# A change to a kernel

A Trainium2 kernel in raw Bass. Each change is traced through the code before it is run; then its result is given, and at the end why.

## The inputs

From the reference program:

~~~python
kernel_name = 'mk_flamingo_gated_d2_seqx_r8_3d5a85'
~~~

The reference program's inputs, by name, type and shape:

~~~text
x: float32 [4, 512, 128]
ctx_1024: float32 [4, 77, 128]
g_xattn: float32 [2]
g_ffn: float32 [2]
L0_xattn_ln_l_w: float32 [128]
L0_xattn_ln_l_b: float32 [128]
L0_xattn_ln_c_w: float32 [128]
L0_xattn_ln_c_b: float32 [128]
L0_xattn_Wq: float32 [128, 1024]
L0_xattn_Wkv: float32 [128, 2048]
L0_xattn_Wo: float32 [1024, 128]
L0_xattn_bo: float32 [128]
L0_ffn_gate_w: float32 [16, 128]
L0_ffn_gate_b: float32 [16]
L0_ffn_We1: float32 [16, 128, 64]
L0_ffn_be1: float32 [16, 64]
L0_ffn_We2: float32 [16, 64, 128]
L0_ffn_be2: float32 [16, 128]
L0_ffn_We3: float32 [16, 128, 64]
L0_ffn_be3: float32 [16, 64]
L0_ffn_ws1: float32 [128, 128]
L0_ffn_bs1: float32 [128]
L0_ffn_ws2: float32 [128, 128]
L0_ffn_bs2: float32 [128]
L0_ffn_ws3: float32 [128, 128]
L0_ffn_bs3: float32 [128]
L1_ffn_Wg: float32 [128, 8]
L1_ffn_alpha: float32 [8]
L1_ffn_ln_w: float32 [8, 128]
L1_ffn_ln_b: float32 [8, 128]
L1_ffn_fc1_w: float32 [8, 128, 512]
L1_ffn_fc1_b: float32 [8, 512]
L1_ffn_fc2_w: float32 [8, 512, 128]
L1_ffn_fc2_b: float32 [8, 128]
~~~

## The kernel

This version passes the check below. Parts that the changes do not touch are left out, as marked.

~~~python
from contextlib import ExitStack
import concourse.bass as bass
from concourse import mybir
ALU = mybir.AluOpType
ACT = mybir.ActivationFunctionType
AX = mybir.AxisListType
F32 = mybir.dt.float32
U32 = mybir.dt.uint32
F32R = mybir.dt.float32r
P = 128
B, N, D = 4, 512, 128
S = 77
# ... lines 13 to 17 left out
E1, F1 = 8, 512
# ... lines 19 to 43 left out
def build(nc, a, out, stage=9):
    ctx = ExitStack()
    with ctx:
# ... lines 47 to 50 left out
        def part(name, region, words, shape):
            return nc.alloc_sbuf_tensor_at(name, shape, F32R, offset=at[region] + 4 * words)
        def sem(name):
            return ctx.enter_context(nc.semaphore(name))
# ... lines 55 to 58 left out
        T2 = sb("T2", [P, W, P])
# ... lines 60 to 63 left out
        ident = sb("ident", [P, P])
# ... lines 65 to 88 left out
        fc1 = R2[:, 0:E1 * F1].rearrange("p (e f) -> p e f", e=E1)
        fc2 = R1[:, 0:4096].rearrange("p (e f d) -> p e f d", e=E1, f=4)
# ... lines 91 to 109 left out
        def r4(shape_free, dt=F32, parts=P):
# ... lines 111 to 119 left out
            if len(shape_free) > 1:
                v = v.rearrange(f"p ({names}) -> p {names}", **{f"a{k}": q for k, q in enumerate(shape_free)})
            return v
        pr = r4([W, E0])
        scr = r4([W, E0])
        t4 = r4([9, W * 4])
        beat = r4([W, 4, 4])
        beat2 = r4([W, 4, 4])
        top = r4([W, 8])
        topi = r4([W, 8], U32)
        topf = r4([W, 8])
        oh1 = r4([W, E0])
        oh2 = r4([W, E0])
        comb = r4([W, E0])
        small = r4([6, W])
        low = sb("low", [P, 4, 4])
        iota_e = sb("iota_e", [P, E0])
        from_last = sb("from_last", [P, E1])
        def rounded(name, shape):
            return sb(name + "_words", shape), part(name, name + "_words", 0, shape)
        combT_words, combT = rounded("combT", [P, N * B])
        sel0_words, sel0 = rounded("sel0", [P, E0 // 2, P])
        sel1_words, sel1 = rounded("sel1", [P, E1, P])
        be2_hi_words, be2_hi = rounded("be2_hi", [P, D])
        be2_lo_words, be2_lo = rounded("be2_lo", [P, D])
        Av = A[:, :, :].rearrange("p b n -> p (b n)")
        def slots(region, lo, n):
            return region[:, lo:lo + n * N].rearrange("p (s n) -> p s n", s=n)
        silu = slots(Av, 0, 3)
        glu = slots(Av, 3 * N, 3)
        A_hi = part("A_hi", "R1", 0, [P, B, HS])
        A_lo = part("A_lo", "A", 0, [P, B, HS])
        latb_lo = part("latb_lo", "Y", 0, [P, B, P])
        latb = Y[:, B:2 * B, :]
        glu_hi = part("glu_hi", "A", 6 * N, [P, 3, N])
        glu_lo = part("glu_lo", "R4", 0, [P, 3, N])
        we1_hi = part("we1_hi", "R3", 0, [P, E0, F0])
        we3_hi = part("we3_hi", "R3", E0 * F0, [P, E0, F0])
        we2_hi = part("we2_hi", "R3", 2 * E0 * F0, [P, E0 // 2, D])
        ws1_hi, ws2_hi, ws3_hi = (part(f"ws{k + 1}_hi", "R3", 3 * E0 * F0 + k * D, [P, D]) for k in range(3))
        we1_lo, we3_lo = (part(f"{k}_lo", k, 0, [P, E0, F0]) for k in ("we1", "we3"))
        we2_lo = part("we2_lo", "we2", 0, [P, E0 // 2, D])
# ... lines 162 to 167 stand in the diff
        fc2_lo = part("fc2_lo", "R1", 0, [P, E1, 4, D])
        x1_hi = part("x1_hi", "Y", 0, [P, W, P])
        x1_lo = part("x1_lo", "Y2", 0, [P, W, P])
        gelu = slots(R3, 0, 4)
        yt = slots(R3, 4 * N, 2)
        cbs = slots(R3, 6 * N, 2)
        gelu_hi = part("gelu_hi", "R4", 0, [P, 4, N])
        gelu_lo = part("gelu_lo", "R4", 4 * N, [P, 4, N])
        b1c = sb("b1c", [P, E1 * 4])
        R3o = [0]
        def r3(*shape_free, parts=P):
            n = 1
            for q in shape_free:
                n *= q
            v = R3[0:parts, R3o[0]:R3o[0] + n]
            R3o[0] += n
            if len(shape_free) > 1:
                names = " ".join(f"a{k}" for k in range(len(shape_free)))
                v = v.rearrange(f"p ({names}) -> p {names}", **{f"a{k}": q for k, q in enumerate(shape_free)})
            return v
        Dt = r3(NR, ROWW)
        mh = r3(NR, ROWW)
        du = r3(NR, CW)
        codes = r3(64)
        rows_up = r3(S + 1)
        rows_down = r3(S + 1)
        picked = r3(2, ROWW)
        found = r3(64)
        bb2 = r3(2 * W)
        R4o[0] = 0
        Rh = r4([NR + 1, ROWW + 1])
        Dsk = r4([NR, ROWW])
        V = r4([NR, ROWW])
        cand = r4([2 * CW + 2])
        won = r4([2 * CW + 2])
        mirror = r4([ROWW])
        cross = r4([12, 1])
        bbS = r4([B, 2, 2, G16])
        R4o[0] = 8 * N
        same, pick1, pick2, rest, comb1 = (r4([W, E1]) for _ in range(5))
        best1, best2, first1, first2, gap, half_tanh, share1, share2, ratio = (r4([W]) for _ in range(9))
# ... lines 209 to 212 left out
        unskew = du.rearrange("p t w -> p (t w)")[:, 0:(NR + 1) * G16].rearrange("p (i c) -> p i c", c=G16)
        def strided(ap, off, *dims):
            return bass.AP(ap.tensor, ap.offset + off, [list(ap.ap[0])] + [list(d) for d in dims])
        jj1 = sb("jj1", [P, CW])
        jj2 = sb("jj2", [P, ROWW])
        keys = sb("keys", [P, 2 * CW + 2])
        own_chunk = sb("own_chunk", [P, G16])
        one_row = sb("one_row", [P, W])
        steps_w = sb("steps_w", [P, ROWW])
        pc = sb("pc", [P, 24])
        (pl, is_down, is_up, m16, kc, m15, sgn, cc, c64a, c64b, sgn2, k64, gbase, ubase, first, block_last, off, hB, last_col,
         q0, q1, c64e) = (pc[:, n:n + 1] for n in range(22))
        jrow = sb("jrow", [S, N])
        vcol = sb("vcol", [S, 2, B])
        Mb = R3[0:S, 0:4 * N].rearrange("p (b n) -> p b n", b=B)
        away = R4[0:S, 0:4 * N].rearrange("p (b n) -> p b n", b=B)
        span = sb("span", [S, 2, B])
        aligned = T1[:, :, :].rearrange("p w n -> p (w n)")
        vq = sb("vq", [S, 4, B])
        vd = sb("vd", [S, 2, B])
        PS = ctx.enter_context(nc.psum_tensor("PS", [P, 8, 512], F32))
        def bank(k, n=512, parts=P, lo=0):
            return PS[0:parts, k, lo:lo + n]
        in_x, in_ctx, in_rows, in_wkv, in_wq, in_wo, in_small, in_e0, in_fc1, in_fc2 = map(sem, [
            "in_x", "in_ctx", "in_rows", "in_wkv", "in_wq", "in_wo", "in_small", "in_e0", "in_fc1", "in_fc2"])
        const0, consts, sel_ready, dve_consts = map(sem, ["const0", "consts", "sel_ready", "dve_consts"])
        ln_math, ln_var, ln_sqrt, ln_shift, ln_dve, ln_act = map(sem, [
            "ln_math", "ln_var", "ln_sqrt", "ln_shift", "ln_dve", "ln_act"])
        t_done, t_evac = map(sem, ["t_done", "t_evac"])
        blocks_done, blocks_act, blocks_dve = map(sem, ["blocks_done", "blocks_act", "blocks_dve"])
        prep_done, prep_act, prep_dve, misc_act, misc_dve = map(sem, [
            "prep_done", "prep_act", "prep_dve", "misc_act", "misc_dve"])
        lat_slot, b_slot, score_done, exp_done, softmax_step, pt_done, pt_free, pv_done, pv_free = map(sem, [
            "lat_slot", "b_slot", "score_done", "exp_done", "softmax_step", "pt_done", "pt_free", "pv_done", "pv_free"])
        logits_done, route, route_exp, combT_done, comb_hi, comb_lo = map(sem, [
            "logits_done", "route", "route_exp", "combT_done", "comb_hi", "comb_lo"])
        in_ln_c, ln_c_done, ln_c_out = map(sem, ["in_ln_c", "ln_c_done", "ln_c_out"])
        be2_split = sem("be2_split")
        b1_done, b1_out, fc1_scaled = map(sem, ["b1_done", "b1_out", "fc1_scaled"])
        up0, silu0, glu0, cb0, scaled0, glu_hi_done, glu_lo_done, down0, acc0 = map(sem, [
# ... lines 253 to 259 stand in the diff
        dtw_init, row_done, pre_done = map(sem, ["dtw_init", "row_done", "pre_done"])
        bb_step, bb_done, bbT_done, bbT_out, dtw_consts = map(sem, [
            "bb_step", "bb_done", "bbT_done", "bbT_out", "dtw_consts"])
        cross_step, choice_step, marked, passed, unskewed = map(sem, [
            "cross_step", "choice_step", "marked", "passed", "unskewed"])
        back, vcol_done, mask_done, al_done = map(sem, ["back", "vcol_done", "mask_done", "al_done"])
        up1, gelu1, cb1, cbs1, gelu_hi_done, gelu_lo_done, down1, y1_used, acc1 = map(sem, [
            "up1", "gelu1", "cb1", "cbs1", "gelu_hi_done", "gelu_lo_done", "down1", "y1_used", "acc1"])
        al_out, al_turned = map(sem, ["al_out", "al_turned"])
        t_hi = sem("t_hi")
        stored = sem("stored")
        T_LAT, T_X1, T_E0, T_X2, T_E1, T_OUT = range(6)
        block = ctx.enter_context(nc.Block())
        xv = a["x"].rearrange("b (c w) d -> (b c) w d", w=W)
        ov = out.rearrange("b (c w) d -> (b c) w d", w=W)
        N_ROWS_DMA = len(COL) + 1
# ... lines 276 to 282 stand in the diff
            lo, hi = COST_BANKS[k]
            return bank(2 + k, (hi - lo) * S).rearrange("p (w i) -> p w i", i=S)
        def cost_rows_down(k):
            lo, hi = COST_BANKS[k]
            return strided(bank(2 + k), S - 1, [S, hi - lo], [-1, NR])
        def cost_out(k):
            lo, hi = COST_BANKS[k]
            return Dt[:, :, lo:hi].rearrange("p i w -> p w i")
        def token_blocks(eng_copy, g):
            src = bank(g % 2).rearrange("p (w b k h) -> p w b k h", w=4, b=B, h=2)
            ins = None
            for h in range(2):
                eng_copy(strided(Av, (16 * h + 4 * g) * P, [P, 4], [C, B], [1, G16]), src[:, :, :, :, h])
                ins = eng_copy(strided(Av, (31 - 16 * h - 4 * g) * P + G16, [-P, 4], [C, B], [1, G16]),
                               src[:, :, :, :, h])
            return ins
        def skewed(c, up):
            p0 = c if up else 2 * G16 - 1 - c
            n = (NR - c) * ROWW
            dst, src = (q.rearrange("p t w -> p (t w)") for q in (Dsk, Dt))
            def part_of(ap, word):
                row = list(ap.ap[0])[0]
                return bass.AP(ap.tensor, ap.offset + p0 * row + word, [[2 * G16 * row, B], [1, n]])
            return part_of(dst, c * ROWW), part_of(src, 0)
        B_GROUPS = [range(0, 4), range(4, 8), range(8, 10)]
        PT_BANKS = [0, 1, 7]
        COMB_BANKS = [2, 5, 6, 7]
        LN_CTX, LN_LAT, LN_E0, LN_DTW, LN_G1 = range(5)
        LN_BY_ACT = [w for w in range(W) if w % 3 == 1]
        LN_BY_DVE = [w for w in range(W) if w % 3 != 1]
        def ln_wait(eng, k, w=W - 1):
            if k == LN_LAT:
                eng.wait_ge(ln_dve, B + w + 1)
                return
            eng.wait_ge(ln_dve, B + W + len(LN_BY_DVE) * (k - LN_E0) + sum(q <= w for q in LN_BY_DVE))
            if w > 0:
                eng.wait_ge(ln_act, len(LN_BY_ACT) * (k - LN_E0) + sum(q <= w for q in LN_BY_ACT))
        SPLIT0 = [(w[:, :], w_hi[:, :], w_lo[:, :])
                  for w, w_hi, w_lo in ((ws1, ws1_hi, ws1_lo), (ws3, ws3_hi, ws3_lo), (ws2, ws2_hi, ws2_lo))]
        SPLIT0 += [(w[:, :, :], w_hi[:, :, :], w_lo[:, :, :])
                   for w, w_hi, w_lo in ((we1, we1_hi, we1_lo), (we3, we3_hi, we3_lo), (we2, we2_hi, we2_lo))]
# ... lines 324 to 344 left out
        def _(sp):
            sp.dma_start(cn[:, :, :], a["ctx_1024"].rearrange("b s d -> s b d")).then_inc(in_ctx, 16)
            for k, name in enumerate(("L0_xattn_ln_c_w", "L0_xattn_ln_c_b")):
# ... lines 348 to 377 left out
            sp.dma_start(fc1, a["L1_ffn_fc1_w"].rearrange("e d f -> d e f")).then_inc(in_fc1, 16)
            sp.dma_start(fc2, a["L1_ffn_fc2_w"].rearrange("e (f i) d -> i e f d", i=P)).then_inc(in_fc2, 16)
# ... lines 380 to 388 left out
        def _(g):
            g.memset(ident[:, :], 0.0).then_inc(const0, 1)
# ... lines 391 to 393 left out
            g.affine_select(out=ident[:, :], in_=ident[:, :], compare_op=ALU.not_equal, fill=1.0, base=0,
# ... lines 395 to 420 left out
            def lat_copy(n, b, j):
# ... lines 422 to 425 left out
                g.tensor_tensor(latb_lo[:, j, :], latb[:, j, :], latb_hi[:, j, :].bitcast(F32), ALU.subtract
# ... lines 427 to 430 left out
            def A_low(b):
                g.wait_ge(A_hi_done, b + 1)
                g.tensor_tensor(A_lo[:, b, :], A[:, b, :], A_hi[:, b, :].bitcast(F32), ALU.subtract).then_inc(A_lo_done, 1)
# ... lines 434 to 458 left out
            for n, (w, w_hi, w_lo) in enumerate(SPLIT0):
                g.wait_ge(w0_hi, n + 1)
                g.tensor_tensor(w_lo, w, w_hi.bitcast(F32), ALU.subtract).then_inc(w0_lo, 1)
            for k in range(4):
# ... lines 463 to 465 left out
                g.tensor_tensor(x0_lo[:, r, :], T1[:, r, :], x0_hi[:, r, :].bitcast(F32), ALU.subtract).then_inc(x0_lo_done, 1)
            g.wait_ge(be2_split, 2)
            g.wait_ge(sel_ready, 9)
            g.tensor_tensor(be2_lo[0:E0, :], be2[0:E0, :], be2_hi[0:E0, :].bitcast(F32), ALU.subtract).then_inc(be2_split, 1)
# ... lines 470 to 494 left out
            made(g.tensor_scalar(sgn2, is_down, -4.0, 2.0, ALU.mult, ALU.add))
            made(g.tensor_scalar(off, is_down, 2.0 * N + 2.0, 0.0, ALU.mult, ALU.add))
            all_made()
            made(g.tensor_tensor(kc, pl, m16, ALU.add))
            made(g.tensor_scalar(hB, is_up, 4096.0, 0.0, ALU.mult, ALU.add))
            made(g.tensor_scalar(q0, is_up, 0.25, 0.0, ALU.mult, ALU.add))
            made(g.tensor_scalar(q1, is_down, 0.25, 0.0, ALU.mult, ALU.add))
            all_made()
            made(g.tensor_tensor(cc, kc, sgn, ALU.mult))
            made(g.tensor_scalar(k64, kc, 64.0, 0.5, ALU.mult, ALU.add))
            all_made()
            made(g.tensor_tensor(cc, cc, m15, ALU.add))
            made(g.tensor_scalar(gbase, is_down, 64.0, k64, ALU.mult, ALU.add))
            made(g.tensor_scalar(ubase, is_down, 62.0, k64, ALU.mult, ALU.add))
            all_made()
            made(g.tensor_scalar(c64b, cc, 64.0, 2.0, ALU.mult, ALU.add))
            made(g.tensor_scalar(c64a, cc, 64.0, 1.0, ALU.mult, ALU.add))
            made(g.tensor_scalar(c64e, cc, 64.0, 64.0, ALU.mult, ALU.add))
            made(g.tensor_scalar(first, cc, 0.0, BIG, ALU.is_gt, ALU.mult))
            made(g.tensor_scalar(block_last, cc, G16 - 1.0, BIG, ALU.is_equal, ALU.mult))
            made(g.tensor_scalar(keys[:, 2 * CW + 1:2 * CW + 2], gbase, 1.0, 0.0, ALU.mult, ALU.add))
            made(g.tensor_scalar(gbase, gbase, 1.0, 0.5, ALU.mult, ALU.add))
            made(g.tensor_scalar(ubase, ubase, 1.0, 1.5, ALU.mult, ALU.add))
            all_made()
            made(g.tensor_scalar(jj2[:, 0:CW], steps_w[:, 0:CW], 2.0, c64b, ALU.mult, ALU.add))
            made(g.tensor_scalar(jj1[:, :], steps_w[:, 0:CW], 2.0, c64a, ALU.mult, ALU.add))
            made(g.tensor_scalar(jj2[:, CW:ROWW], block_last, 1.0, -1.0, ALU.mult, ALU.add))
            made(g.tensor_scalar(keys[:, 0:ROWW], steps_w[:, :], sgn2, gbase, ALU.mult, ALU.add))
            made(g.tensor_scalar(keys[:, ROWW:2 * CW + 1], steps_w[:, 0:CW], sgn2, ubase, ALU.mult, ALU.add))
            made(g.tensor_scalar(own_chunk[:, :], steps_w[:, 0:G16], cc, 1.0, ALU.is_equal, ALU.mult))
            made(g.tensor_scalar(one_row[:, :], steps_w[:, 0:W], kc, 1.0, ALU.is_equal, ALU.mult))
            all_made()
            made(g.tensor_tensor(keys[:, CW:ROWW], keys[:, CW:ROWW], q0, ALU.add))
            made(g.tensor_tensor(keys[:, 0:1], keys[:, 0:1], q1, ALU.add))
            assert dc[0] == N_DTW_CONSTS, dc[0]
            g.wait_ge(ln_dve, B + W + len(LN_BY_DVE) * (LN_DTW - LN_E0) + 1)
            var, rstd = lnw[:, 5, :], lnw[:, 10, :]
            g.tensor_tensor(bb2[:, 0:W], var, rstd, ALU.mult).then_inc(bb_step, 1)
            g.wait_ge(bb_step, 1)
            g.tensor_tensor(bb2[:, 0:W], bb2[:, 0:W], rstd, ALU.mult).then_inc(bb_step, 1)
            g.wait_ge(bb_step, 2)
# ... lines 536 to 558 stand in the diff
            v.sem_inc(glu0, 3)
            v.sem_inc(gelu_lo_done, 4)
            v.sem_inc(y1_used, 2)
            def col(name, k=0):
                return cols[:, COL[name] + k:COL[name] + k + 1]
            m = [0]
            def ln_step(ins):
                ins.then_inc(ln_math, 1)
                m[0] += 1
            def ln_so_far():
                v.wait_ge(ln_math, m[0])
            def ln_statistics(k, src, n, ready, forms, parts=P):
                for w in range(n):
                    ready(w)
                    ins = v.bn_stats(stats[0:parts, w, :], src[:, w, :])
                ln_step(ins)
                ln_so_far()
                q = lnw[0:parts, :, 0:n]
                st = stats[0:parts, 0:n, :]
                v.tensor_tensor(q[:, 1, :], st[:, :, 1], st[:, :, 4], ALU.subtract)
                v.tensor_tensor(q[:, 0, :], st[:, :, 1], st[:, :, 4], ALU.add)
                ln_step(v.tensor_tensor(q[:, 2, :], st[:, :, 2], st[:, :, 5], ALU.add))
                ln_so_far()
                ln_step(v.scalar_tensor_tensor(out=q[:, 4, :], in0=q[:, 1, :], scalar=0.25, in1=q[:, 1, :],
                                               op0=ALU.mult, op1=ALU.mult))
                v.tensor_scalar(q[:, 3, :], q[:, 0, :], 0.5, None, ALU.mult)
                ln_so_far()
                ln_step(v.scalar_tensor_tensor(out=q[:, 5, :], in0=q[:, 2, :], scalar=1.0 / D, in1=q[:, 4, :],
                                               op0=ALU.mult, op1=ALU.add))
                ln_so_far()
                f = len(forms)
                for i, (scale, shift) in enumerate(forms):
                    ins = v.tensor_scalar(q[:, 6 + i, :], q[:, 5, :], scale, shift, ALU.mult, ALU.add)
                ins.then_inc(ln_var, 1)
                var, root, rstd = q[:, 6:6 + f, :], q[:, 8:8 + f, :], q[:, 10:10 + f, :]
                v.wait_ge(ln_sqrt, k + 1)
                ln_step(v.reciprocal(rstd, root))
                ln_so_far()
                ln_step(v.scalar_tensor_tensor(out=root, in0=rstd, scalar=-0.5, in1=var, op0=ALU.mult, op1=ALU.mult))
                ln_so_far()
# ... lines 599 to 602 left out
            def ln_apply(src, dst, ws, i=0, parts=P):
# ... lines 604 to 606 left out
                for w in ws:
                    v.tensor_scalar(dst[:, w, :], src[:, w, :], lnw[0:parts, 3, w:w + 1],
                                    lnw[0:parts, 10 + i, w:w + 1], ALU.subtract, ALU.mult).then_inc(ln_dve, 1)
            ONE_NORM = [(1.0, EPS)]
            TWO_NORMS = [(1.0 + EPS, EPS * EPS)]
            def add_back(k, groups=range(4)):
                for g in groups:
                    v.wait_ge(t_done, 4 * k + g + 1)
# ... lines 615 to 623 left out
            for g in range(4):
                v.wait_ge(t_done, 4 * T_LAT + g + 1)
# ... lines 626 to 645 left out
            def attention(b, last):
# ... lines 647 to 652 left out
                v.tensor_scalar(T2[:, :, bass.ds(b * C, C)], bank(6).rearrange("p (w c) -> p w c", w=W),
# ... lines 654 to 689 left out
            def comb_low_group(order, g, k, n):
                v.wait_ge(comb_hi, order + 1)
                r = slice(N * g, N * g + N)
                v.tensor_tensor(combT[LO:LO + n, r], bank(k, parts=n), combT[0:n, r].bitcast(F32), ALU.subtract
                                ).then_inc(comb_lo, 1)
            def comb_low(layer, n):
                for g, k in enumerate(COMB_BANKS):
# ... lines 697 to 705 left out
            did(v.tensor_tensor(scr, lg, per_token(small[:, 0, :], E0), ALU.subtract))
# ... lines 707 to 757 left out
            def block0(b, last):
                for u in range(9):
# ... lines 760 to 766 left out
                    v.tensor_tensor(glu_lo[:, u % 3, :], glu[:, u % 3, :], glu_hi[:, u % 3, :].bitcast(F32),
                                    ALU.subtract).then_inc(glu_lo_done, 1)
# ... lines 769 to 773 left out
            def last_block_added(w):
                if w == 0:
                    add_back(T_X2, range(3))
                if w == 12:
                    add_back(T_X2, [3])
                v.wait_ge(t_evac, 4 * T_X2 + w // 4 + 1)
# ... lines 780 to 831 left out
            def rises(n):
                lo, hi = CHOICE[n]
                v.tensor_tensor(rise[:, lo:hi, 0:CW], V[:, lo:hi, 1:ROWW], V[:, lo:hi, 0:CW], ALU.subtract
# ... lines 835 to 912 left out
            for n, t in enumerate(range(NR - 1, -1, -1)):
# ... lines 914 to 939 left out
            v.tensor_tensor(vd[:, :, :], vd[:, :, :], down, ALU.subtract).then_inc(vcol_out, 1)
# ... lines 941 to 943 left out
            v.scalar_tensor_tensor(out=span[:, 0, :], in0=vcol[:, 0, :], scalar=-1.0, in1=vcol[:, 1, :],
                                   op0=ALU.mult, op1=ALU.subtract).then_inc(vcol_out, 1)
            v.tensor_tensor(span[:, 1, :], vcol[:, 1, :], vcol[:, 0, :], ALU.subtract).then_inc(vcol_out, 1)
            v.wait_ge(vcol_out, 6)
            for b in range(B):
                v.wait_ge(away_done, b + 1)
                v.tensor_scalar(Mb[:, b, :], away[:, b, :], span[:, 1, b:b + 1], None, ALU.is_le).then_inc(mask_done, 1)
# ... lines 951 to 960 left out
            high_halves(T_E1, T2, x1_hi)
            def gelu_low(b, u):
                n = 32 * b + u
                v.wait_ge(gelu_hi_done, n + 1)
                v.tensor_tensor(gelu_lo[:, u % 4, :], gelu[:, u % 4, :], gelu_hi[:, u % 4, :].bitcast(F32),
                                ALU.subtract).then_inc(gelu_lo_done, 1)
# ... lines 967 to 1000 left out
            did(v.tensor_tensor(gap, best1, best2, ALU.subtract))
# ... lines 1002 to 1055 left out
            def block_out(g):
                v.wait_ge(t_done, 4 * T_OUT + g + 1)
# ... lines 1058 to 1067 left out
        def _(s):
# ... lines 1069 to 1093 left out
            s.activation(ln_c[:, :], bank(6, 2), ACT.Copy).then_inc(ln_c_out, 1)
            for n in range(N_PREP):
                if BY_ACT[n]:
                    s.wait_ge(prep_done, n + 1)
                    if n == I_CT:
                        s.activation(cT[:, :, :], bank(2 + n % 4, B * S).rearrange("p (b s) -> p b s", b=B), ACT.Copy,
# ... lines 1100 to 1104 left out
                    else:
                        prep_out(n, lambda o, i: s.activation(o, i, ACT.Copy)).then_inc(prep_act, 1)
# ... lines 1107 to 1109 left out
                if n >= I_BT and n < I_B and (n - I_BT) % 3 == 2 and b < B:
# ... lines 1111 to 1113 left out
                    s.activation(A_hi[:, b, :], A[:, b, :], ACT.Copy).then_inc(A_hi_done, 1)
# ... lines 1115 to 1120 left out
            def exps(n, jj):
                s.wait_ge(pt_done, 3 * n + 3)
                h0 = 0
                for k, nh in enumerate(SCORE_HEADS):
# ... lines 1125 to 1128 left out
            def weights_out(n, b, j):
                for g in range(3):
# ... lines 1131 to 1135 left out
                    if g < 2:
                        s.activation(PT[:, k0:k0 + 4, P * j:P * j + P], src, ACT.Copy).then_inc(pt_free, 1)
                    else:
                        s.activation(PT[:, 8, P * j:P * j + P], src[:, 0, :], ACT.Copy)
                        s.activation(PT[0:KC[9], 9, P * j:P * j + P], src[0:KC[9], 1, :], ACT.Copy).then_inc(pt_free, 1)
# ... lines 1141 to 1150 left out
            def t_copy(k, dst):
                for g in range(4):
                    s.wait_ge(t_done, 4 * k + g + 1)
                    s.activation(dst[:, 4 * g:4 * g + 4, :], bank(g % 2).rearrange("p (w n) -> p w n", w=4),
                                 ACT.Copy).then_inc(t_evac, 1)
            s.wait_ge(in_e0, 16 * 8)
            for w, w_hi, _ in SPLIT0:
                s.activation(w_hi, w, ACT.Copy).then_inc(w0_hi, 1)
            s.wait_ge(sel_ready, 9)
            for k in (0, LO):
                s.activation(be2_hi[k:k + E0, :], be2[k:k + E0, :], ACT.Copy).then_inc(be2_split, 1)
# ... lines 1162 to 1164 left out
            def comb_high_group(order, g, k, n):
                s.wait_ge(combT_done, order + 1)
                s.activation(combT[0:n, N * g:N * g + N], bank(k, parts=n), ACT.Copy).then_inc(comb_hi, 1)
            def comb_high(layer, n):
                for g, k in enumerate(COMB_BANKS):
# ... lines 1170 to 1180 left out
            def glu_high(b, u):
# ... lines 1182 to 1187 left out
                s.activation(glu_hi[:, u % 3, :], glu[:, u % 3, :], ACT.Copy).then_inc(glu_hi_done, 1)
            def block0(b, last):
# ... lines 1190 to 1196 left out
                s.activation(T2[:, bass.ds(4 * b, 4), :], bank(6).rearrange("p (w n) -> p w n", w=4), ACT.Identity,
# ... lines 1198 to 1205 left out
            with s.Fori(0, B - 1) as b:
                block0(b, False)
            block0(B - 1, True)
            bring(ACT.Sqrt)
            ln_root(LN_DTW)
            ln_apply(LN_DTW, X, Y)
            def half(g):
                s.wait_ge(blocks_done, g + 1)
                token_blocks(lambda o, i: s.activation(o, i, ACT.Copy), g).then_inc(blocks_act, 1)
            half(0)
            s.wait_ge(bbT_done, 1)
            bbT = bank(7, P, lo=256).rearrange("p (b k h) -> p b h k", b=B, h=2)
            s.activation(bbS[:, :, :, 0, :], bbT, ACT.Copy, scale=is_up)
            for h in range(2):
                ins = s.activation(bbS[:, :, h, 1, :], bbT[:, :, 1 - h, :], ACT.Copy, scale=is_down)
            ins.then_inc(bbT_out, 1)
            half(2)
            def rows_up_to(k):
                s.wait_ge(cost_mm, k + 1)
                s.activation(cost_out(k), cost_bank(k)[:, :, 0:NR], ACT.Copy, scale=is_up).then_inc(cost_up, 1)
            def root(k):
                lo, hi = COST_BANKS[k]
                s.wait_ge(cost_down, k + 1)
                s.activation(Dt[:, :, lo:hi], Dt[:, :, lo:hi], ACT.Sqrt).then_inc(cost_sqrt, 1)
            rows_up_to(0)
            for k in range(1, len(COST_BANKS)):
                rows_up_to(k)
                root(k - 1)
            root(len(COST_BANKS) - 1)
            s.wait_ge(dtw_init, 1)
            s.wait_ge(cost_sqrt, len(COST_BANKS))
            for c in range(G16):
                s.dma_start(*skewed(c, False)).then_inc(skew[c], 16)
            s.wait_ge(b1_done, 1)
            for e in range(E1):
                s.activation(fc1[:, e, :], fc1[:, e, :], ACT.Copy, scale=cols[:, COL["ln_w"] + e:COL["ln_w"] + e + 1]
                             ).then_inc(fc1_scaled, 1)
            for e in range(E1):
                s.wait_ge(fc1_scaled, e + 1)
                s.activation(fc1_hi[:, e, :], fc1[:, e, :], ACT.Copy).then_inc(fc_hi, 1)
# ... lines 1246 to 1251 stand in the diff
            for b in range(B):
                s.wait_ge(al_done, b + 1)
                s.activation(aligned[:, N * b:N * b + N], bank(3 + b), ACT.Copy).then_inc(al_out, 1)
            bring(ACT.Sqrt)
            ln_root(LN_G1, 2)
            ln_apply(LN_G1, X, Y2, 1)
            t_copy(T_E1, T2)
            bring(ACT.Gelu_apprx_tanh)
            def gelu_unit(b, u):
                n = 32 * b + u
                s.wait_ge(up1, n + 1)
                s.wait_ge(gelu_lo_done, n + 1)
                s.activation(gelu[:, u % 4, :], bank(u % 4), ACT.Gelu_apprx_tanh, bias=b1c[:, u:u + 1]).then_inc(gelu1, 1)
            def gelu_high(b, u):
                n = 32 * b + u
                s.wait_ge(gelu1, n + 5)
                s.wait_ge(down1, n + 1)
                s.activation(gelu_hi[:, u % 4, :], gelu[:, u % 4, :], ACT.Copy).then_inc(gelu_hi_done, 1)
            s.wait_ge(b1_out, 1)
            for u in range(32):
                gelu_unit(0, u)
                gelu_high(0, u)
                if u == 1:
                    s.wait_ge(route, R_COMB0 + R_GAP1)
                    s.activation(half_tanh, gap, ACT.Tanh, scale=0.5).then_inc(route_exp, 1)
                if u == 6:
                    comb_high_group(4, 0, 7, E1)
                if u - 1 in COMB_AT:
                    g = COMB_AT[u - 1]
                    comb_high_group(4 + g, g, 6 + ((u - 1) // 4 + 1) % 2, E1)
            with s.Fori(1, B) as b:
                for u in range(32):
                    gelu_unit(b, u)
                    gelu_high(b, u)
        @block.tensor
        def _(pe):
            pe.sem_inc(pt_done, 12)
            pe.sem_inc(pv_done, 1)
            pe.sem_inc(down0, 3)
            pe.sem_inc(down1, 4)
            def t_set(k, src, ready, after=None):
                for g in range(4):
# ... lines 1294 to 1296 left out
                    for w in range(4 * g, 4 * g + 4):
                        ready(w)
                        ins = pe.transpose(bank(g % 2, P, lo=P * (w % 4)), src[:, w, :], ident[:, :])
                    ins.then_inc(t_done, 1)
# ... lines 1301 to 1304 left out
            def warm(n, k=7):
                for _ in range(n):
                    pe.matmul(bank(k, P), ident[:, :], ident[:, :], start=True, stop=True)
# ... lines 1308 to 1317 left out
            def transpose_comb_group(src, g, k, n):
                for q in range(4):
                    ins = pe.transpose(bank(k, P, n, P * q), src[:, 4 * g + q, 0:n], ident[:, :])
# ... lines 1321 to 1334 left out
            for b in range(B):
                ins = pe.transpose(bank(2, S, lo=S * b), cn[:, b, :], ident[0:S, 0:S])
            ins.then_inc(prep_done, 1)
            pe.wait_ge(in_ln_c, 32)
            pe.transpose(bank(6, 2), ln_c_rows[:, :], ident[0:2, 0:2]).then_inc(ln_c_done, 1)
            pe.wait_ge(ln_dve, B)
            for b in range(B):
                ins = pe.transpose(bank(3, S, lo=S * b), cln[:, b, :], ident[0:S, 0:S])
# ... lines 1343 to 1349 left out
            for g in range(2):
                k = item(I_WQ + g)
                for q in range(4):
                    ins = pe.transpose(bank(k, P, lo=P * q), wq[:, P * (4 * g + q):P * (4 * g + q + 1)], ident[:, :])
# ... lines 1354 to 1356 left out
            pe.transpose(bank(k, NROWS), rows[:, :], ident[0:NROWS, 0:NROWS])
            pe.transpose(bank(k, E0, lo=NROWS), gate_rows[:, :], ident[0:E0, 0:E0]).then_inc(prep_done, 1)
# ... lines 1359 to 1373 left out
            for b in range(B):
                for g, ks in enumerate(B_GROUPS):
                    k = item(I_B + 3 * b + g)
                    for q in ks:
                        ins = pe.transpose(bank(k, P, KC[q], P * (q % 4)), BT[:, b, P * q:P * q + KC[q]], ident[:, :])
                    ins.then_inc(prep_done, 1)
            have(N_PREP - 1)
            def split_product(dst, w_hi, w_lo, x_hi, x_lo, start=True, stop=True, before_last=None):
                pe.matmul(dst, w_lo, x_hi, start=start, stop=False)
                pe.matmul(dst, w_hi, x_lo, start=False, stop=False)
                if before_last is not None:
                    pe.wait_ge(*before_last)
                return pe.matmul(dst, w_hi, x_hi, start=False, stop=stop)
            def scores(n, b, jj):
                pe.wait_ge(lat_slot, n + 1)
                h0 = 0
                for k, nh in enumerate(SCORE_HEADS):
# ... lines 1391 to 1400 left out
            def transpose_weights(n, j):
                pe.wait_ge(softmax_step, 4 * n + 4)
                for g, ks in enumerate(B_GROUPS):
                    pe.wait_ge(pt_free, 3 * n + g + 1)
                    for q in ks:
                        ins = pe.transpose(bank(PT_BANKS[g], P, KC[q], P * (q % 4)),
                                           Et[:, j, P * q:P * q + KC[q]], ident[:, :])
                    ins.then_inc(pt_done, 1)
            def attention(b, last):
# ... lines 1410 to 1416 left out
                for q, kc in enumerate(KC):
# ... lines 1418 to 1427 left out
            t_set(T_X1, T2, lambda w: None)
# ... lines 1429 to 1441 left out
            def block0(b, last):
                cols_b = bass.ds(b * N, N)
                for u in range(9):
# ... lines 1445 to 1447 left out
                    if u == 0:
                        pe.wait_ge(comb_lo, 4)
# ... lines 1450 to 1469 left out
            for g, k in enumerate(COMB_BANKS):
                transpose_comb_group(comb, g, k, E0)
            pe.wait_ge(comb_lo, 2)
# ... lines 1473 to 1478 left out
            t_set(T_X2, T2, lambda w: pe.wait_ge(acc0, 2 + w // 4))
# ... lines 1480 to 1488 left out
                context_squares(k)
            for g in range(4):
                if g < 2:
                    pe.wait_ge(t_evac, 4 * T_X2 + g + 3)
                else:
                    pe.wait_ge(blocks_act if g == 2 else blocks_dve, 1)
                for w in range(4 * g, 4 * g + 4):
                    ln_wait(pe, LN_DTW, w)
                    ins = pe.transpose(bank(g % 2, P, lo=P * (w % 4)), Y[:, w, :], ident[:, :])
                ins.then_inc(blocks_done, 1)
                if g == 1:
                    pe.wait_ge(bb_done, 1)
                    for b in range(B):
                        ins = pe.matmul(PS[C * b:C * b + C, 7, 256:256 + P], bb2, ident[:, :], start=True, stop=True)
                    ins.then_inc(bbT_done, 1)
            pe.wait_ge(bbT_out, 1)
            context_squares(5)
            pe.wait_ge(dtw_consts, N_DTW_CONSTS)
            for k, (lo, hi) in enumerate(COST_BANKS):
                for h in range(2):
                    w0, w1 = max(lo, W * h), min(hi, W * h + W)
                    if w0 >= w1:
                        continue
                    for b in range(B):
                        pe.matmul(PS[C * b:C * b + C, 2 + k, S * (w0 - lo):S * (w1 - lo)],
                                  bbS[C * b:C * b + C, b, h, :, :].rearrange("p d k -> p (d k)"),
                                  one_row[C * b:C * b + C, w0 - W * h:w1 - W * h].unsqueeze(2).to_broadcast(
                                      [C, w1 - w0, S]),
                                  start=False, stop=False)
            pe.wait_ge(blocks_act, 2)
            pe.wait_ge(blocks_dve, 2)
            for k, (lo, hi) in enumerate(COST_BANKS):
                for w in range(lo, hi):
                    for b in range(B):
                        ins = pe.matmul(PS[C * b:C * b + C, 2 + k, S * (w - lo):S * (w - lo) + S],
                                        TQ[:, w, C * b:C * b + C], cT[:, b, :], start=False, stop=(w == hi - 1))
                ins.then_inc(cost_mm, 1)
            pe.wait_ge(in_fc1, 16)
            for e in range(E1):
                for f in range(4):
# ... lines 1529 to 1534 stand in the diff
            by_side = ident[:, :].rearrange("p (b d k) -> p b d k", b=B, d=2)
            for n, (x, d) in enumerate(((rows_up[:, 0:S], 0), (rows_down[:, 0:S], 1),
                                        (rows_up[:, 1:S + 1], 0), (rows_down[:, 1:S + 1], 1))):
                ins = pe.matmul(bank(2, B * G16, S, lo=B * G16 * n).rearrange("p (b k) -> p b k", b=B), x,
                                by_side[:, :, d, :], start=True, stop=True)
            ins.then_inc(vcol_done, 1)
# ... lines 1541 to 1546 stand in the diff
            for k in range(4):
                if k > 1:
                    pe.wait_ge(al_used, k - 1)
                for w in range(4 * k, 4 * k + 4):
                    tokens = aligned.rearrange("p (n w) -> p w n", w=W)[:, w, :]
                    ins = pe.transpose(bank(k % 2, P, lo=P * (w % 4)), tokens, ident[:, :])
                ins.then_inc(al_turned, 1)
            warm(48)
            t_set(T_E1, Y2, normed(LN_G1), logits(T_E1, T2, wg1[:, :], E1))
            pe.wait_ge(x1_lo_done, 1)
            def up_unit1(b, u, before_last=None):
# ... lines 1558 to 1565 stand in the diff
                split_product(bank(u % 4), fc1_hi[:, e, f], fc1_lo[:, e, f], x_hi, x_lo, before_last=before_last
                              ).then_inc(up1, 1)
            def transpose_out(g):
                pe.wait_ge(gelu1, 32 * B + g + 1)
                for w in range(4 * g, 4 * g + 4):
                    ins = pe.transpose(bank(g, P, lo=P * (w % 4)), T1[:, w, :], ident[:, :])
                ins.then_inc(t_done, 1)
            def spread(b, e):
                pe.matmul(bank(6 + e % 2), sel1[:, e, :], combT[:, bass.ds(b * N, N)],
                          start=True, stop=True).then_inc(cb1, 1)
            def block1(b, first=False, last=False):
                for u in range(32):
                    e, f = u // 4, u % 4
                    if last and u > 29:
                        transpose_out(u - 30)
                    free = (y1_used, E1 * b + e + 1) if f == 0 else None
                    if not (last and u > 29):
                        up_unit1(b, u + 2, free)
                    if first and u == 5:
# ... lines 1585 to 1590 stand in the diff
                    if first and u in COMB_AT:
                        pe.wait_ge(cbs1, e)
                        transpose_comb_group(comb1, COMB_AT[u], 6 + (e + 1) % 2, E1)
                    if f == 0 and not (first and e < 2):
                        if first and u - 3 in COMB_AT:
                            pe.wait_ge(comb_lo, 4 + COMB_AT[u - 3] + 1)
                        spread(b, e)
                    pe.wait_ge(gelu_lo_done, 32 * b + u + 5)
                    split_product(bank(4 + e % 2), fc2_hi[:, e, f, :], fc2_lo[:, e, f, :], gelu_hi[:, f, :],
                                  gelu_lo[:, f, :], start=(f == 0), stop=(f == 3)).then_inc(down1, 1)
            pe.wait_ge(t_evac, 4 * T_E1 + 3)
            pe.wait_ge(t_hi, 4 + 3)
            up_unit1(0, 0)
            pe.wait_ge(t_evac, 4 * T_E1 + 4)
# ... lines 1605 to 1611 stand in the diff
            transpose_out(2)
            pe.wait_ge(acc1, 7 * B)
            transpose_out(3)
_INS = ["x", "ctx_1024", "g_xattn", "g_ffn",
        "L0_xattn_ln_l_w", "L0_xattn_ln_l_b", "L0_xattn_ln_c_w", "L0_xattn_ln_c_b", "L0_xattn_Wq", "L0_xattn_Wkv",
        "L0_xattn_Wo", "L0_xattn_bo", "L0_ffn_gate_w", "L0_ffn_gate_b", "L0_ffn_We1", "L0_ffn_be1", "L0_ffn_We2",
        "L0_ffn_be2", "L0_ffn_We3", "L0_ffn_be3", "L0_ffn_ws1", "L0_ffn_bs1", "L0_ffn_ws2", "L0_ffn_bs2",
        "L0_ffn_ws3", "L0_ffn_bs3", "L1_ffn_Wg", "L1_ffn_alpha", "L1_ffn_ln_w", "L1_ffn_ln_b", "L1_ffn_fc1_w",
        "L1_ffn_fc1_b", "L1_ffn_fc2_w", "L1_ffn_fc2_b"]
def kernel(**inputs):
    import numpy as _np
    import concourse.bacc as _bacc
    from concourse import mybir as _mybir
    from concourse.bass_utils import run_bass_kernel_spmd as _run
    nc = _bacc.Bacc("TRN2", target_bir_lowering=False, num_devices=1)
    arrays, args = {}, {}
    for name in _INS:
        v = _np.ascontiguousarray(inputs[name])
        arrays[f"in_{name}"] = v
        args[name] = nc.dram_tensor(f"in_{name}", v.shape, _mybir.dt.from_np(v.dtype), kind="ExternalInput").ap()
    out = nc.dram_tensor("out_0", (B, N, D), F32, kind="ExternalOutput").ap()
    build(nc, args, out)
    r = _run(nc, [arrays], core_ids=[0])
    return r.results[0]["out_0"]
~~~

## The check

Each version is built for the chip and then run in the instruction-level simulator with its race detector on. The run must end, and the outputs must be finite and agree with the reference within bounds. A version can fail by a data race, a semaphore race, a deadlock, NaN or inf, wrong values, a read of memory that it has not written, or a refusal by the build. The simulator fills memory that was never written with NaN and refuses most reads of bytes that still belong to an earlier tile.

## Change 1, to the kernel above

~~~diff
--- before.py
+++ after.py
@@ -162,6 +162,7 @@
         ws1_lo, ws2_lo, ws3_lo = (part(f"{k}_lo", k, 0, [P, D]) for k in ("ws1", "ws2", "ws3"))
         x0_hi = part("x0_hi", "Bc", 0, [P, W, P])
         x0_lo = part("x0_lo", "Bc", W * P, [P, W, P])
+        minus_one = part("minus_one", "T2", 0, [P, P])
         fc1_hi = part("fc1_hi", "A", 0, [P, E1, F1])
         fc2_hi = part("fc2_hi", "Bc", 0, [P, E1, 4, D])
         fc1_lo = part("fc1_lo", "R2", 0, [P, E1, F1])
@@ -253,7 +254,8 @@
             "up0", "silu0", "glu0", "cb0", "scaled0", "glu_hi_done", "glu_lo_done", "down0", "acc0"])
         A_hi_done, A_lo_done, lat_part = map(sem, ["A_hi_done", "A_lo_done", "lat_part"])
         w0_hi, w0_lo, x0_lo_done = map(sem, ["w0_hi", "w0_lo", "x0_lo_done"])
-        fc_hi, fc_lo, x1_lo_done = map(sem, ["fc_hi", "fc_lo", "x1_lo_done"])
+        fc_hi, fc_rest, fc_lo, x1_lo_done = map(sem, ["fc_hi", "fc_rest", "fc_lo", "x1_lo_done"])
+        minus_ready = sem("minus_ready")
         cost_mm, cost_up, cost_down, cost_sqrt = map(sem, ["cost_mm", "cost_up", "cost_down", "cost_sqrt"])
         al_used, vcol_out, away_done = map(sem, ["al_used", "vcol_out", "away_done"])
         skew = [sem(f"skew{c}") for c in range(G16)]
@@ -276,7 +278,8 @@
         N_SMALL = 5
         N_CONSTS = 1 + 4
         N_DTW_CONSTS = 40
-        EARLY = 4
+        FC_WORDS = [(fc1[:, e, :], fc1_hi[:, e, :], fc1_lo[:, e, :]) for e in range(E1)]
+        FC_WORDS += [tuple(q[:, e, :, :].rearrange("p f d -> p (f d)") for q in (fc2, fc2_hi, fc2_lo)) for e in range(E1)]
         COMB_AT = {13: 1, 17: 2, 21: 3}
         COST_BANKS = [(0, 6), (6, 12), (12, 18), (18, 24), (24, 30), (30, 32)]
         def cost_bank(k):
@@ -536,23 +539,13 @@
             g.tensor_scalar(bb2[:, 0:W], bb2[:, 0:W], float(D), 0.0, ALU.mult, ALU.add).then_inc(bb_step, 1)
             g.wait_ge(bb_step, 3)
             g.tensor_copy(bb2[:, W:2 * W], strided(bb2, W - 1, [-1, W])).then_inc(bb_done, 1)
-            def weights_low(e):
-                g.wait_ge(fc_hi, e + 1)
-                g.tensor_tensor(fc1_lo[:, e, :], fc1[:, e, :], fc1_hi[:, e, :].bitcast(F32), ALU.subtract).then_inc(fc_lo, 1)
-                g.wait_ge(fc_hi, E1 + e + 1)
-                g.tensor_tensor(fc2_lo[:, e, :, :], fc2[:, e, :, :], fc2_hi[:, e, :, :].bitcast(F32),
-                                ALU.subtract).then_inc(fc_lo, 1)
-            g.wait_ge(mask_done, B)
-            for e in range(EARLY):
-                weights_low(e)
+            g.wait_ge(t_done, 4 * T_X2 + 4)
+            g.tensor_scalar(minus_one[:, :], ident[:, :], -1.0, 0.0, ALU.mult, ALU.add).then_inc(minus_ready, 1)
             for k in range(4):
                 r = slice(4 * k, 4 * k + 4)
                 g.wait_ge(t_evac, 4 * T_E1 + k + 1)
                 g.wait_ge(t_hi, 4 + k + 1)
                 g.tensor_tensor(x1_lo[:, r, :], T2[:, r, :], x1_hi[:, r, :].bitcast(F32), ALU.subtract).then_inc(x1_lo_done, 1)
-            g.wait_ge(comb_lo, 5)
-            for e in range(EARLY, E1):
-                weights_low(e)
         @block.vector
         def _(v):
             v.sem_inc(pv_free, 1)
@@ -1246,6 +1239,9 @@
             s.wait_ge(in_fc2, 16)
             for e in range(E1):
                 s.activation(fc2_hi[:, e, :, :], fc2[:, e, :, :], ACT.Copy).then_inc(fc_hi, 1)
+            for m, (_, _, w_lo) in enumerate(FC_WORDS):
+                s.wait_ge(fc_rest, m + 1)
+                s.activation(w_lo, bank(3 + m % 4), ACT.Copy).then_inc(fc_lo, 1)
             for b in range(B):
                 s.wait_ge(vcol_out, 6)
                 s.activation(away[:, b, :], jrow[:, :], ACT.Abs, bias=span[:, 0, b:b + 1]).then_inc(away_done, 1)
@@ -1529,6 +1525,13 @@
                     ins = pe.matmul(bank(1, 1, lo=4 * e + f), fc1[:, e, P * f:P * f + P],
                                     cols[:, COL["ln_b"] + e:COL["ln_b"] + e + 1], start=True, stop=True)
             ins.then_inc(b1_done, 1)
+            pe.wait_ge(minus_ready, 1)
+            for m, (w, w_hi, _) in enumerate(FC_WORDS):
+                pe.wait_ge(fc_hi, m + 1)
+                if m >= 4:
+                    pe.wait_ge(fc_lo, m - 3)
+                pe.matmul(bank(3 + m % 4), ident[:, :], w, start=True, stop=False)
+                pe.matmul(bank(3 + m % 4), minus_one[:, :], w_hi, start=False, stop=True).then_inc(fc_rest, 1)
             pe.wait_ge(back, NR - 7)
             warm(24)
             pe.wait_ge(unskewed, 3)
@@ -1541,6 +1544,8 @@
             warm(20)
             for b in range(B):
                 pe.wait_ge(mask_done, b + 1)
+                if b == 0:
+                    pe.wait_ge(fc_lo, 2 * E1)
                 pe.matmul(bank(3 + b), cn[:, b, :], Mb[:, b, :], start=True, stop=True).then_inc(al_done, 1)
             pe.wait_ge(al_out, B)
             pe.wait_ge(b1_out, 1)
@@ -1558,8 +1563,6 @@
                 n = 32 * b + u
                 if u > 31:
                     b, u = b + 1, u - 32
-                if u % 4 == 0:
-                    pe.wait_ge(fc_lo, 2 * (u // 4) + 2)
                 e, f = u // 4, slice(P * (u % 4), P * (u % 4) + P)
                 x_hi, x_lo = (q[:, bass.ds(4 * b, 4), :].rearrange("p w n -> p (w n)") for q in (x1_hi, x1_lo))
                 pe.wait_ge(gelu1, n + 1)
@@ -1585,6 +1588,7 @@
                         pe.wait_ge(route, R_COMB0 + R_L1)
                         transpose_comb_group(comb1, 0, 7, E1)
                     if first and u == 7:
+                        pe.wait_ge(x1_lo_done, 4)
                         pe.wait_ge(comb_lo, 5)
                         spread(0, 0)
                         spread(0, 1)
@@ -1605,7 +1609,6 @@
             pe.wait_ge(t_hi, 4 + 4)
             up_unit1(0, 1)
             block1(0, first=True)
-            pe.wait_ge(x1_lo_done, 4)
             with pe.Fori(1, B - 1) as b:
                 block1(b)
             block1(B - 1, last=True)
~~~

### Trace

1. The diff, in order.
 - `minus_one`: an F32R view [P, P] over the first 128 words of T2.
 - New semaphores `fc_rest` and `minus_ready`.
 - `EARLY` goes. `FC_WORDS` lists 16 triples (8 of fc1, 8 of fc2), each 512 words wide.
 - GpSimd: `weights_low` goes, with its waits on `fc_hi`, `mask_done` and `comb_lo`. A `minus_one` write appears behind `t_done`.
 - ScalarE: 16 copies from `bank(3 + m % 4)` to `w_lo`, incrementing `fc_lo`.
 - TensorE: 16 pairs of matmuls into banks 3 to 6, incrementing `fc_rest`.
 - TensorE: a `fc_lo` wait of 16 before the first alignment matmul.
 - TensorE: the `fc_lo` wait in `up_unit1` goes. The `x1_lo_done` wait of 4 moves to `u == 7` of the first block.

2. The bytes of `minus_one`. T2 is read by `t_set(T_X2, T2, ...)`, whose four groups raise `t_done` up to 4 * T_X2 + 4. GpSimd waits for exactly that, so all those transposes have finished. Each group first waits for `acc0`, so the block 0 writes into T2 precede them. The next printed writer is `t_copy(T_E1, T2)` on ScalarE, which waits for `t_done` 4 * T_E1 + 1. That transpose stands after the 16 pairs on TensorE, and the Trainium skill's page on the tensor engine says matmuls start and complete in program order. The last read of `minus_one` is therefore over before T2 is overwritten.

3. Is `minus_one` ready and legal? TensorE runs `pe.wait_ge(minus_ready, 1)` before the first use. GpSimd reads `ident` and writes SBUF, never PSUM. Its output is a tile of F32R type, the type it also writes for `x1_lo`. `ident` was complete before any transpose, and the `t_done` wait follows those transposes. The value is -1 on the diagonal and 0 elsewhere.

4. Shapes and types of the pair. `ident` with `w` is F32 with F32, and `minus_one` with `w_hi` is F32R with F32R. Output is 512 fp32 columns, one whole bank. For fc2, `fc2[:, e, :, :]` is 4 by 128 contiguous words, merged to 512; the hi and lo views have the same layout. The first matmul has `start=True`, the second `start=False`, and nothing else enters that bank between them. The result is w minus w_hi, which ScalarE writes as F32R, the quantity the removed subtraction gave. Mixing the two operand types within one accumulation is not restricted by the Trainium skill; PSUM holds fp32 in both cases.

5. Do banks 3 to 6 still hold cost data? `cost_bank(k)` is bank 2 + k, so banks 3 to 6 are k = 1 to 4. ScalarE reads them in `rows_up_to`; the down rows are read before `cost_down`. `root(k)` waits for `cost_down`, and ScalarE then waits for `cost_sqrt` of 6 before any `fc_hi`. Matmul m = 0 waits for `fc_hi` of 1, so both readers of all six banks have finished.

6. Bank reuse inside the loop. m = 0 uses bank 3, m = 3 bank 6. m = 4 returns to bank 3 and waits for `fc_lo` of 1, meaning copy 0 is complete. m = 9 uses bank 5 and waits for 6, so copies 0 to 5 are done, including m = 5 of that bank. m = 15 uses bank 6 and waits for 12, which covers m = 11. ScalarE copy m waits for `fc_rest` of m + 1. No engine meets another in one bank.

7. The in-place low halves. `fc1_lo` lies on R2 over fc1 and `fc2_lo` on R1 over fc2. Copy m overwrites `w` of item m. Its readers are the b1 matmuls, the scaling and high copy on ScalarE, and the new fp32 matmul. `fc_rest` of m + 1 comes from TensorE after the b1 matmuls and after `fc_hi` of m + 1, so it covers all three. The high parts lie in A and Bc and are untouched.

8. Can ScalarE and TensorE wait on each other in a circle? ScalarE's 16 `fc_hi` increments need `b1_done`, `in_fc1` data and `in_fc2`; none needs the new TensorE loop. TensorE at m = 4 waits for copy 0, which ScalarE reaches after all 16 high copies, and copy 0 needs only `fc_rest` of 1. At the end ScalarE goes on to `away`, which needs `vcol_out`, and TensorE to `back` and `vcol_done`. Neither lies ahead of the loop. `minus_ready` needs only the T_X2 transposes and the earlier GpSimd steps, whose `bb_done` TensorE has already passed. The chain runs forward.

9. Next users of banks 3 to 6. `warm(24)` uses bank 7 and the vcol matmuls bank 2. The alignment matmuls use 3 + b, and at b = 0 TensorE waits for `fc_lo` of 16. All copies are out before bank 3 is rewritten.

10. Removed waits. `up_unit1` and the `fc2_lo` product relied on `fc_lo`; on TensorE the wait of 16 stands earlier in the same queue and covers every e. GpSimd's `mask_done` and `comb_lo` gates protected only its own weight work; the `x1_lo` loop keeps `t_evac` and `t_hi`. `x1_lo` overwrites Y2 group k after the `t_evac` of group k, hence after its transposes.

11. The moved `x1_lo_done`. Prefetched units during u = 0 to 6 of block 0 are units 2 to 8, all with b = 0, which need `x1_lo[:, 0:4]`, covered by `x1_lo_done` of 1. The b = 1 units are issued at u = 30 and 31, after the wait of 4 at `u == 7`. GpSimd can reach 4 from `t_evac` and `t_hi` counts that TensorE already demanded before `block1`. This closes safely and earlier than before.

12. Semaphore discipline. `fc_lo` is now raised only by ScalarE, `fc_rest` only by TensorE, `minus_ready` only by GpSimd, each monotonic, with no clear printed. About 120 semaphores are named, below the 256 on the core, of which some are reserved. Left-out DVE lines could touch PSUM during the pass, but no printed line puts them in banks 3 to 6.

13. Weighing. The riskiest new access is the reuse of cost banks 3 to 6, closed by `s.wait_ge(cost_sqrt, len(COST_BANKS))` ahead of `fc_hi`; the T2 alias is closed by the `t_done` wait. No fault was found, so the version is expected to pass, with remaining doubt in unprinted lines.

Verdict before the run: it passes the check (chance of passing: 86 in 100).

### Result

The version passed the check.

## Why change 1 passed

A near version failed with a data race:

~~~text
RaceCondition: Single-core race (core 0)
READ(x1_lo_79) without proper synchronization with prior op WRITE(x1_lo_79) which is Pool instruction #143, but this READ is only synchronized with Pool instructions through #142.
Prior Instruction I-443 :  PL TensorTensor wait:S[t_hi]>=6 out=[dt.float32r@x1_lo_79_set+512:[[2048, 128], [1, 512]]] in=[dt.float32@T2_set+512:[[2048, 128], [1, 512]], dt.float32@x1_hi_78_set+512:[[2048, 128], [1, 512]]] op=AluOpType.subtract  update:S[x1_lo_done]++1
[cut]
~~~

From that version to this one:

~~~diff
--- before.py
+++ after.py
@@ -1589,4 +1589,5 @@
                         transpose_comb_group(comb1, 0, 7, E1)
                     if first and u == 7:
+                        pe.wait_ge(x1_lo_done, 4)
                         pe.wait_ge(comb_lo, 5)
                         spread(0, 0)
@@ -1609,5 +1610,4 @@
             up_unit1(0, 1)
             block1(0, first=True)
-            pe.wait_ge(x1_lo_done, 4)
             with pe.Fori(1, B - 1) as b:
                 block1(b)
~~~

The most fragile place is TensorE's read of `x1_lo` group 1. `block1(0, first=True)` prefetches through `up_unit1(b, u + 2, free)`, so at u = 30 and 31 it issues units 32 and 33, which `up_unit1` turns into b = 1.

In the original kernel those reads were covered indirectly. Pool ran `weights_low(e)` for e = 4 to 7 after the `x1_lo` loop, and `up_unit1` at u = 16 waited for `fc_lo` of 10. The first eight increments came from e = 0 to 3, so 10 meant the loop was done. The change makes ScalarE raise `fc_lo` and removes that wait, so the cover is gone.

The near version kept `pe.wait_ge(x1_lo_done, 4)` after `block1(0, first=True)`, too late for the prefetch. Its message names the write at `x1_lo_79_set+512` behind `t_hi` >= 6, which is k = 1. The read is ordered through Pool #142, one instruction short of #143; it is likely unit 32, as the message does not print it.

This version places the wait at `u == 7`, before any b = 1 unit. The deciding rule comes from the message and code: a cross-engine read needs a wait that covers its producer's write, directly or indirectly.

The trace in hindsight. The forecast was right, and step 11 decided it: "The b = 1 units are issued at u = 30 and 31, after the wait of 4". One number is false, in step 6: "m = 9 uses bank 5". 9 % 4 is 1, so m = 9 and m = 5 both use bank 4; the wait value 6 is right and the conclusion stands. Step 10 treats the lost `fc_lo` wait as weight cover and leaves out that it also ordered `x1_lo`; step 11 supplies the direct line. Step 5 rests on left-out lines for the `cost_down` reads, and step 2 on none being a later reader of T2. The pass settles these two, and mixing F32 with F32R pairs in one accumulation, for the simulator; on a chip they are not run.

To carry over. When a semaphore's producer moves to another engine or a wait on it is removed, list every buffer that wait ordered indirectly through the old producer's queue, and check prefetches that cross into the next block against a direct wait.
